# A change to a kernel

A Trainium2 kernel in raw Bass. Each change is traced through the code before it is run; then its result is given, and at the end why.

## The inputs

From the reference program:

~~~python
kernel_name = 'mk_seq_preln_d2_jaxref_r8_6cfa47'
~~~

The reference program's inputs, by name, type and shape:

~~~text
L0_attn_x: float32 [2, 1024, 256]
L0_attn_w_qkv: float32 [768, 256]
L0_attn_w_proj: float32 [256, 256]
L0_attn_b_proj: float32 [256]
L0_ffn_Wg: float32 [2, 256]
L0_ffn_W0a: float32 [512, 256]
L0_ffn_b0a: float32 [512]
L0_ffn_W0b: float32 [256, 512]
L0_ffn_b0b: float32 [256]
L0_ffn_W1a: float32 [512, 256]
L0_ffn_b1a: float32 [512]
L0_ffn_W1b: float32 [256, 512]
L0_ffn_b1b: float32 [256]
L1_attn_Wq: float32 [256, 2048]
L1_attn_bq: float32 [2048]
L1_attn_Wk: float32 [256, 2048]
L1_attn_bk: float32 [2048]
L1_attn_Wv: float32 [256, 2048]
L1_attn_bv: float32 [2048]
L1_attn_Wo: float32 [2048, 256]
L1_attn_bo: float32 [256]
L1_ffn_w1: float32 [1024, 256]
L1_ffn_b1: float32 [1024]
L1_ffn_w2: float32 [256, 1024]
L1_ffn_b2: float32 [256]
~~~

## The kernel

This version passes the check below. Parts that the changes do not touch are left out, as marked.

~~~python
from contextlib import ExitStack
import concourse.bass as bass
from concourse import mybir
from concourse.alu_op_type import AluOpType as ALU
ACT = mybir.ActivationFunctionType
AX = mybir.AxisListType
F32 = mybir.dt.float32
F32R = mybir.dt.float32r
P = 128
B, T, C = 2, 1024, 256
TB = T // P
NT = B * TB
CH = C // P
G = 512
NG = B * T // G
TPG = G // P
EPS_LN = 1e-5
H0, D0 = 8, 32
HPH = P // D0
VW = D0 + 1
NW = P + HPH
EPS_A = 1e-15
H1, D1 = 16, 128
SCALE = float(D1) ** -0.5
QH = 4
QUADS = H1 // QH
KB = B + B * CH
XW = C + 2
F0, F1 = 512, 1024
FT = 4
UNITS = 2 * NG
def hidden(k, g, e):
    return [("H", k, g, e, f) for f in range(FT)]
def outputs(k, g, e):
    return [("Y", k, g, e, q) for q in range(2)]
def weave(main, *extra):
    plan = []
    for n, item in enumerate(main):
        plan.append(item)
        plan += extra[n] if n < len(extra) else []
    return plan
def make_plan():
    plan = [("S", 0, 0), ("W", "qkv"), ("N", 0, 0), ("T", 0, 0), ("S", 0, 1), ("kv", 0), ("N", 0, 1), ("kv", 1), ("vk", 0),
            ("T", 0, 1), ("kv", 2), ("vk", 1), ("kv", 3), ("vk", 2), ("q", 0), ("S", 0, 2), ("kv", 4), ("vk", 3), ("q", 1),
            ("kv", 5), ("vk", 4), ("N", 0, 2), ("q", 2), ("kv", 6), ("vk", 5), ("q", 3), ("kv", 7), ("vk", 6),
            ("T", 0, 2), ("vk", 7), ("S", 0, 3), ("kv", 8), ("bd", 0), ("kv", 9), ("vk", 8), ("N", 0, 3), ("W", "proj")]
    plan += weave([("kv", 10), ("vk", 9), ("kv", 11), ("vk", 10), ("kv", 12), ("vk", 11), ("kv", 13),
                   ("vk", 12), ("kv", 14), ("vk", 13), ("kv", 15), ("vk", 14)],
                  [("nd", 0)], [("T", 0, 3), ("W", "wg"), ("nd", 1)], [("W", "w0a")], [("nd", 2)],
                  [("W", "w0b")], [("nd", 3)], [("OT", 0), ("W", "w1a"), ("nd", 4)], [("pr", 0), ("W", "w1b"), ("nd", 5)],
                  [("pr", 1)], [("S", 1, 0), ("nd", 6)], [("N", 1, 0)], [("nd", 7)])
    plan += [("T", 1, 0), ("vk", 15), ("q", 4), ("bd", 1), ("q", 5), ("OT", 1), ("q", 6), ("q", 7)]
    plan += weave(hidden(1, 0, 0), [("gate", 0), ("pr", 2)], [("mk", 0), ("pr", 3), ("S", 1, 1)], [("nd", 8)],
                  [("mb", 0), ("nd", 9)])
    plan += weave(hidden(1, 0, 1), [("nd", 10), ("N", 1, 1)], [("nd", 11)], [("OT", 2), ("nd", 12)],
                  [("nd", 13), ("T", 1, 1)])
    plan += weave(outputs(1, 0, 0), [("pr", 4), ("nd", 14)], [("pr", 5), ("nd", 15)])
    plan += weave(hidden(1, 1, 0), [("OT", 3), ("gate", 1), ("S", 1, 2)], [("pr", 6)], [("N", 1, 2)], [("pr", 7), ("mk", 1), ("mb", 1)])
    plan += weave(outputs(1, 0, 1), [("S", 1, 3)], [("wo", 0)])
    plan += weave(hidden(1, 1, 1), [("T", 1, 2)], [], [("wo", 1)], [("wo", 2), ("gate", 2)])
    plan += weave(outputs(1, 1, 0), [("N", 1, 3)], [("wo", 3)])
    plan += weave(hidden(1, 2, 0), [], [], [], [("mk", 2), ("mb", 2), ("wo", 4)])
    plan += weave(outputs(1, 1, 1), [("S", 2, 0)])
    plan += weave(hidden(1, 2, 1), [("T", 1, 3)], [("N", 2, 0)], [("wo", 5)], [("gate", 3)])
    plan += weave(outputs(1, 2, 0), [("R", 2, 0)], [("S", 2, 1)])
    plan += weave(hidden(1, 3, 0), [("wo", 6)], [("N", 2, 1)], [], [("mk", 3), ("mb", 3)])
    plan += weave(outputs(1, 2, 1), [("wo", 7)], [("R", 2, 1)])
    plan += weave(hidden(1, 3, 1), [("S", 2, 2)], [], [], [("N", 2, 2), ("ws",)])
    plan += weave(outputs(1, 3, 0), [("R", 2, 2)], [("gr", 0)])
    plan += weave(outputs(1, 3, 1), [], [("S", 2, 3), ("gr", 1), ("N", 2, 3), ("qw", "k", 0), ("evG", 0), ("evR", 0)])
    plan += [("gr", 2), ("R", 2, 3), ("qw", "v", 0), ("gr", 3), ("qw", "q", 0), ("evG", 1), ("kb", 0, 0), ("kb", 0, 1)]
    plan += weave([("kb", 0, i) for i in range(2, KB)], [("evR", 1)], [], [("fa", 0)], [("qw", "k", 1)])
    between = {0: [[("fa", 3)], [("fs",)], [("ft", 0)], [("ft", 1)]], 1: [[("ft", 2)], [("ft", 3)], [("ft", 4)], [("S", 3, 0)]],
               2: [[("ft", 5)], [], [("ft", 6)], [("ft", 7)]]}
    for Q in range(QUADS):
        plan += [("s", Q, 0), ("s", Q, 1)]
        if Q < QUADS - 1:
            bt = between[Q]
            extra = {0: [("fa", 1)], 1: [], 2: [("N", 3, 0)]}[Q], {0: [("fa", 2)], 1: [], 2: [("T", 3, 0)]}[Q]
            plan += [("z", Q, 0), ("kb", Q + 1, 0), ("p", Q, 0), ("z", Q, 1)] + extra[0] + [("kb", Q + 1, 1)]
            plan += extra[1] + [("p", Q, 1), ("t", Q, 0), ("kb", Q + 1, 2), ("z", Q, 2), ("t", Q, 1)]
            plan += [("qw", "q", Q + 1)] + bt[0] + [("z", Q, 3), ("kb", Q + 1, 3), ("o", Q, 0)] + bt[1]
            plan += [("qw", "v", Q + 1), ("kb", Q + 1, 4)] + bt[2] + [("kb", Q + 1, 5)]
            plan += ([("qw", "k", Q + 2)] if Q + 2 < QUADS else []) + [("o", Q, 1)] + bt[3]
    h = hidden(3, 0, 0)
    plan += [("z", 3, 0), ("p", 3, 0), h[0], ("z", 3, 1), ("t", 3, 0), ("p", 3, 1), ("z", 3, 2), h[1], ("t", 3, 1), h[2],
             ("z", 3, 3), ("S", 3, 2), ("o", 3, 0), h[3], ("o", 3, 1), ("N", 3, 2)]
    plan += weave(hidden(3, 0, 1), [], [], [("T", 3, 2)])
    plan += outputs(3, 0, 0)
    plan += weave(hidden(3, 2, 0), [("S", 3, 1)], [], [("N", 3, 1)])
    plan += outputs(3, 0, 1)
    plan += weave(hidden(3, 2, 1), [("T", 3, 1)], [("S", 3, 3)])
    plan += weave(outputs(3, 2, 0), [("N", 3, 3)])
    plan += hidden(3, 1, 0) + outputs(3, 2, 1)
    plan += weave(hidden(3, 1, 1), [("T", 3, 3)])
    plan += outputs(3, 1, 0) + hidden(3, 3, 0) + outputs(3, 1, 1) + hidden(3, 3, 1) + outputs(3, 3, 0) + outputs(3, 3, 1)
    return plan
PLAN = make_plan()
assert len(set(PLAN)) == len(PLAN)
assert [i[1:] for i in PLAN if i[0] == "S"] == [i[1:] for i in PLAN if i[0] == "N"]
AT = {item: n for n, item in enumerate(PLAN)}
def earlier(kind, item, **fixed):
    return sum(1 for n in PLAN[:AT[item]] if n[0] == kind and all(n[int(k[1:])] == v for k, v in fixed.items()))
def turn(item):
    return earlier("T", item) + earlier("OT", item)
def transformer(nc, x_in, wqkv, wproj, bproj, wg, w0a, b0a, w0b, b0b, w1a, b1a, w1b, b1b,
                wq, wk, wv, wo, bk, bqc, bvc, bo, f1, fb1, f2, fb2, ident_in, out):
    with ExitStack() as ctx:
        def place(name, shape, dt, at):
            where = (at[0] + 31) // 32 * 32
            size = 4
            for n in shape[1:]:
                size *= n
            at[0] = where + size
            return nc.alloc_sbuf_tensor_at(name, shape, dt, offset=where)
        def sem(name):
            return ctx.enter_context(nc.semaphore(name))
# ... lines 118 to 159 left out
        def ffn_buffers(tag, at):
            hf, hh, hl = place(f"hf{tag}", [P, 2, G], F32, at), [], []
            for e in range(2):
                hh.append(place(f"hh{tag}{e}", [P, FT, G], F32R, at))
                hl.append(place(f"hl{tag}{e}", [P, FT, G], F32R, at))
            return hf, hh, hl
# ... lines 166 to 177 left out
        BD = place("BD", [P, CH, NW], F32, lin)
# ... lines 179 to 196 left out
        S = place("S", [P, QH, B, D1], F32, ovr)
# ... lines 198 to 228 left out
        FF = {1: ff0, 3: ff1}
        ps = ctx.enter_context(nc.psum_tensor("ps", [P, 8, 512], F32))
# ... lines 231 to 238 left out
        xT_filled, xT_hi, xT_lo = sem("xT_filled"), sem("xT_hi"), sem("xT_lo")
# ... lines 240 to 258 left out
        gr_filled, gr_hi, gr_lo = sem("gram_filled"), sem("gram_hi"), sem("gram_lo")
# ... lines 260 to 264 left out
        s_filled, s_ready, s_max, s_neg = sem("s_filled"), sem("s_ready"), sem("s_max"), sem("s_neg")
# ... lines 266 to 269 left out
        def wait(eng, s, v):
            if v > 0:
                eng.wait_ge(s, v)
        def f32(ap):
            return ap.bitcast(F32)
        def x_final(k, g):
            if k == 0:
                return x_in_s[g], 16
            if k == 1:
                return x1_added, 2 * (g + 1)
            if k == 2:
                return y_added[1], 2 * (unit_of(1, g, 1) + 1)
            return o_added, QUADS * (1 + g % 2)
        def unit_of(k, g, e):
            return earlier("H", ("H", k, g, e, 0), _1=k) // FT
        def ring_free(k, g):
            n = earlier("N", ("N", k, g)) - 2
            if n < 0:
                return xn_ready, 0
            k2, g2 = [i[1:] for i in PLAN if i[0] == "N"][n]
            if k2 == 2:
                return xr_lo, g2 + 1
            return xT_filled, CH * (turn(("T", k2, g2)) + 1)
        def buffers_free(eng, k, u):
            if k == 1 and u == 0:
                for w in wshape:
                    eng.wait_ge(w0_lo[w], 1)
            if k == 3 and u == 0:
                for w in "kqv":
                    eng.wait_ge(w_lo[w], QUADS)
                eng.wait_ge(b_filled, KB * QUADS)
            if k == 3 and u == 1:
                eng.wait_ge(s_filled, 2 * QUADS)
                eng.wait_ge(z_filled, QH * QUADS)
        def bias_turn(k, g):
            return sum(1 for n in PLAN[:AT[("N", k, g)] + 1] if n[0] == "N" and n[1] != 1)
        def slot(k, g):
            return earlier("N", ("N", k, g)) % 2
        def span(g):
            return slice(g % 2 * G, (g % 2 + 1) * G)
        def gram_bank(b):
            return 4 if b == 0 else 0
        def key_bank(Q, i):
            return (6 if Q == 0 else 0) + i % 2
        block = ctx.enter_context(nc.Block())
        @block.sync
        def _(sp):
            xv = x_in.rearrange("b (p t) c -> p b t c", p=P)
            def load_x(g):
                sp.dma_start(x[:, g * TPG:(g + 1) * TPG, :],
                             xv[:, g // 2, g % 2 * TPG:(g % 2 + 1) * TPG, :]).then_inc(x_in_s[g], 16)
            load_x(0)
            sp.dma_start(ident[:], ident_in).then_inc(id_in, 16)
            sp.dma_start(raw0["qkv"][:], wqkv.rearrange("(c p) n -> p c n", p=P)).then_inc(w0_in["qkv"], 16)
            load_x(1)
            sp.dma_start(rows0[:, 0, :], bproj.partition_broadcast(P)).then_inc(cst_in, 16)
            load_x(2)
            load_x(3)
            sp.dma_start(raw0["proj"][:], wproj.rearrange("(c p) n -> p c n", p=P)).then_inc(w0_in["proj"], 16)
            sp.dma_start(wgs[:], wg.rearrange("(c p) n -> p c n", p=P)).then_inc(cst_in, 16)
            for dst, src in ((b0as[:], b0a), (b1as[:], b1a), (fb1s[:], fb1), (bqcs[:], bqc), (bvcs[:], bvc),
                             (rows0[:, 1, :], b0b.partition_broadcast(P)), (rows0[:, 2, :], b1b.partition_broadcast(P)),
                             (rows1[:, 0, :], bo.partition_broadcast(P)), (rows1[:, 1, :], fb2.partition_broadcast(P))):
                sp.dma_start(dst, src).then_inc(cst_in, 16)
            for k, src in (("w0a", w0a), ("w0b", w0b), ("w1a", w1a), ("w1b", w1b)):
                sp.dma_start(raw0[k][:], src.rearrange("(c p) n -> p c n", p=P)).then_inc(w0_in[k], 16)
# ... lines 336 to 338 left out
            def load_quad(k, Q):
                w = {"q": wq, "k": wk, "v": wv}[k]
                wait(sp, w_lo[k], Q)
                sp.dma_start(raw[k][:], w.rearrange("(c p) n -> p c n", p=P)[:, :, Q * 512:(Q + 1) * 512])\
                  .then_inc(raw_in[k], 16)
# ... lines 344 to 364 left out
        def _(pool):
# ... lines 366 to 368 left out
            for item in PLAN:
                kind, *at = item
                if kind == "W":
                    k, = at
                    pool.wait_ge(w0_hi[k], 1)
                    if k == "wg":
                        nc.gpsimd.tensor_tensor(wgp[:, :, 2:4], wgs[:], f32(wgp[:, :, 0:2]),
                                                ALU.subtract).then_inc(w0_lo[k], 1)
                    else:
                        nc.gpsimd.tensor_tensor(wl0[k][:], raw0[k][:], f32(wh0[k][:]),
                                                ALU.subtract).then_inc(w0_lo[k], 1)
                elif kind == "S":
                    n = earlier("S", item)
                    pool.wait_ge(var_ready, n + 1)
                    nc.gpsimd.tensor_tensor(rstd[:, n % 2, :], vare[:, n % 2, :], mhalf[:],
                                            ALU.pow).then_inc(rstd_ready, 1)
                elif kind == "N" and at[0] != 1:
                    k, g = at
                    n = earlier("N", item)
                    if n == 0:
                        pool.wait_ge(cst_in, 16 * 11)
                    pool.wait_ge(xn_ready, TPG * (n + 1))
                    row = {0: rows0[:, 0:1, :], 2: rows1[:, 0:1, :], 3: rows1[:, 1:2, :]}[k]
                    xs = x[:, g * TPG:(g + 1) * TPG, :]
                    nc.gpsimd.tensor_tensor(xs, xs, row.to_broadcast([P, TPG, C]), ALU.add).then_inc(biased, 1)
                elif kind == "H":
                    k, g, e, f = at
                    u = unit_of(k, g, e)
                    i = FT * u + f
                    hf, hh, hl = FF[k]
                    if f == 0:
# ... lines 400 to 402 left out
                    nc.gpsimd.tensor_tensor(hl[u % 2][:, f, :], hf[:, i % 2, :], f32(hh[u % 2][:, f, :]),
                                            ALU.subtract).then_inc(h_lo[k], 1)
                elif kind == "wo":
                    t, = at
                    pool.wait_ge(wo_hi, t + 1)
                    nc.gpsimd.tensor_tensor(wol[:, t, :], woraw[:, t, :], f32(woh[:, t, :]),
                                            ALU.subtract).then_inc(wo_lo, 1)
                elif kind == "R":
                    k, g = at
# ... lines 412 to 414 left out
                    nc.gpsimd.tensor_tensor(xrl[g // 2][:, tiles, 0:C], xn[:, n * TPG:(n + 1) * TPG, :],
                                            f32(xrh[g // 2][:, tiles, 0:C]), ALU.subtract).then_inc(xr_lo, 1)
                elif kind == "qw":
                    k, Q = at
                    pool.wait_ge(w_hi[k], Q + 1)
                    nc.gpsimd.tensor_tensor(wl[k][:], raw[k][:], f32(wh[k][:]), ALU.subtract).then_inc(w_lo[k], 1)
                elif kind == "kb" and at[1] < B * CH:
                    Q, i = at
# ... lines 423 to 425 left out
                    nc.gpsimd.tensor_tensor(Bl[:, b, c, :], Bf[:, n % 2, :], f32(Bh[:, b, c, :]),
                                            ALU.subtract).then_inc(b_lo, 1)
                elif kind == "z":
                    Q, h = at
                    n = QH * Q + h
                    pool.wait_ge(z_hi, n + 1)
                    nc.gpsimd.tensor_tensor(Zl[:, h, :, :], Zf[:, n % 2, :].rearrange("p (b c) -> p b c", b=B),
                                            f32(Zh[:, h, :, :]), ALU.subtract).then_inc(z_lo, 1)
        @block.scalar
        def _(act):
            act.wait_ge(ones_set, 2)
            nc.scalar.activation(ones[:], onesf[:], ACT.Copy).then_inc(ones_set, 1)
            for item in PLAN:
                kind, *at = item
                if kind == "W":
                    k, = at
                    if k == "wg":
                        act.wait_ge(cst_in, 16 * 11)
                        nc.scalar.activation(wgp[:, :, 0:2], wgs[:], ACT.Copy).then_inc(w0_hi[k], 1)
                    else:
                        act.wait_ge(w0_in[k], 16)
                        nc.scalar.activation(wh0[k][:], raw0[k][:], ACT.Copy).then_inc(w0_hi[k], 1)
                elif kind in ("T", "OT"):
                    n = turn(item)
                    for c in range(CH):
                        act.wait_ge(xT_filled, CH * n + c + 1)
                        if kind == "T":
                            k, g = at
                            if k == 3 and g // 2 == 1:
                                act.wait_ge(f_tern, 2 * FT)
                            dst = xTh[g // 2][:, c, span(g)]
                        else:
                            wait(act, pr_filled, 2 * at[0])
                            dst = Oh[:, c, :]
                        nc.scalar.activation(dst, ps[:, 6 + c, :], ACT.Copy).then_inc(xT_hi, 1)
                elif kind == "kv":
                    i, = at
                    act.wait_ge(kv_filled, i + 1)
                    wait(act, kv_used, i - 1)
                    nc.scalar.activation(Kh[:, i % 2, :], ps[:, i % 2, 0:C], ACT.Relu)
                    nc.scalar.activation(Vh0[:, i % 2, :, 0:D0],
                                         ps[:, i % 2, C:2 * C].rearrange("p (h d) -> p h d", d=D0),
                                         ACT.Copy).then_inc(kv_hi, 1)
                elif kind == "q":
                    i, = at
                    h, ch = i % 4 // 2, i % 2
                    act.wait_ge(q_filled, i + 1)
                    nc.scalar.activation(Qh[:, h, ch * G:(ch + 1) * G], ps[:, 4 + i % 2, :], ACT.Relu).then_inc(q_hi, 1)
                elif kind == "bd":
                    act.wait_ge(bd_done, at[0] + 1)
                    nc.scalar.activation(BDh[:], BD[:], ACT.Copy).then_inc(bd_hi, 1)
                elif kind == "H":
                    k, g, e, f = at
# ... lines 479 to 490 left out
                elif kind == "wo":
                    t, = at
                    act.wait_ge(pr_filled, NT // 2)
                    act.wait_ge(wo_in, 32)
                    nc.scalar.activation(woh[:, t, :], woraw[:, t, :], ACT.Copy).then_inc(wo_hi, 1)
                elif kind == "R":
                    k, g = at
                    n = slot(k, g)
                    act.wait_ge(xn_ready, TPG * (earlier("N", ("N", k, g)) + 1))
                    act.wait_ge(h_filled[1], FT * (unit_of(1, g // 2 * 2 + 1, 1) + 1))
                    nc.scalar.activation(xrh[g // 2][:, g % 2 * TPG:(g % 2 + 1) * TPG, 0:C],
                                         xn[:, n * TPG:(n + 1) * TPG, :], ACT.Copy).then_inc(xr_hi, 1)
                elif kind == "ws":
                    act.wait_ge(ws_filled, 1)
                    nc.scalar.activation(wosum[:], ps[:, 4, :].rearrange("p (s c) -> p s c", s=2),
                                         ACT.Copy).then_inc(ws_read, 1)
                elif kind == "evR":
                    b, = at
                    for c in range(CH):
                        nc.scalar.activation(Rh[:, c, :, b, :],
                                             ps[:, gram_bank(b) + 2 + c, :].rearrange("p (s c) -> p s c", s=2),
                                             ACT.Copy).then_inc(gr_hi, 1)
                elif kind == "evG":
                    b, = at
                    act.wait_ge(gr_filled, b + 1)
                    for c in range(CH):
                        nc.scalar.activation(Gh[:, b, c, :], ps[:, gram_bank(b) + c, 0:C], ACT.Copy).then_inc(gr_hi, 1)
                    if b == B - 1:
                        act.wait_ge(sx_ready, B * CH)
                        nc.scalar.activation(sxh[:], sx[:].rearrange("p c (b a) -> p c b a", a=1).to_broadcast([P, CH, B, P]),
                                             ACT.Copy).then_inc(sx_hi, 1)
                elif kind == "qw":
                    k, Q = at
# ... lines 524 to 527 left out
                    wait(act, used, n)
                    nc.scalar.activation(wh[k][:], raw[k][:], ACT.Copy).then_inc(w_hi[k], 1)
                elif kind == "kb" and at[1] < B * CH:
                    Q, i = at
                    n = B * CH * Q + i
                    act.wait_ge(b_taken, KB * Q + i + 1)
                    wait(act, s_filled, 2 * Q)
                    nc.scalar.activation(Bh[:, i // CH, i % CH, :], Bf[:, n % 2, :], ACT.Copy).then_inc(b_hi, 1)
                elif kind == "s":
                    Q, a = at
# ... lines 538 to 542 left out
                elif kind == "z":
# ... lines 544 to 547 left out
                    nc.scalar.activation(Zh[:, h, :, :], Zf[:, n % 2, :].rearrange("p (b c) -> p b c", b=B),
                                         ACT.Copy).then_inc(z_hi, 1)
                elif kind == "t":
                    Q, a = at
                    act.wait_ge(t_filled, 2 * Q + a + 1)
                    wait(act, o_filled, 2 * (Q - 1) + a + 1)
                    nc.scalar.activation(PTh[:, a, :, :, :], ps[:, 6 + a, :].rearrange("p (h b q) -> p h b q", h=2, b=B),
                                         ACT.Copy).then_inc(pt_hi, 1)
                elif kind == "fa":
                    j, = at
# ... lines 558 to 563 left out
        def _(dve):
            chain = [0]
            def link(ins):
                chain[0] += 1
                ins.then_inc(dve_chain, 1)
                dve.wait_ge(dve_chain, chain[0])
# ... lines 570 to 575 left out
            for item in PLAN:
# ... lines 577 to 590 left out
                elif kind == "N":
# ... lines 592 to 594 left out
                    wait(dve, *ring_free(k, g))
                    if k == 3 and slot(k, g) == 1:
                        dve.wait_ge(f_tern, 2 * FT)
                    for i in range(TPG):
                        nc.vector.tensor_scalar(xn[:, (n % 2) * TPG + i, :], x[:, g * TPG + i, :],
                                                mv[:, n % 2, i, 0:1], rstd[:, n % 2, i:i + 1],
                                                ALU.subtract, ALU.mult).then_inc(xn_ready, 1)
                elif kind in ("T", "OT"):
                    n = turn(item)
                    for c in range(CH):
                        dve.wait_ge(xT_hi, CH * n + c + 1)
                        if kind == "T":
                            hi, lo = (m[at[1] // 2][:, c, span(at[1])] for m in (xTh, xTl))
                        else:
                            hi, lo = Oh[:, c, :], Ol[:, c, :]
                        nc.vector.tensor_tensor(lo, ps[:, 6 + c, :], f32(hi), ALU.subtract).then_inc(xT_lo, 1)
                elif kind == "kv":
                    i, = at
                    dve.wait_ge(kv_hi, i + 1)
                    nc.vector.scalar_tensor_tensor(Kl[:, i % 2, :], ps[:, i % 2, 0:C], 0.0, f32(Kh[:, i % 2, :]),
                                                   ALU.max, ALU.subtract)
                    nc.vector.tensor_tensor(Vl0[:, i % 2, :, 0:D0],
                                            ps[:, i % 2, C:2 * C].rearrange("p (h d) -> p h d", d=D0),
                                            f32(Vh0[:, i % 2, :, 0:D0]), ALU.subtract).then_inc(kv_lo, 1)
                elif kind == "q":
                    i, = at
                    h, ch = i % 4 // 2, i % 2
                    dve.wait_ge(q_hi, i + 1)
                    nc.vector.scalar_tensor_tensor(Ql[:, h, ch * G:(ch + 1) * G], ps[:, 4 + i % 2, :], 0.0,
                                                   f32(Qh[:, h, ch * G:(ch + 1) * G]),
                                                   ALU.max, ALU.subtract).then_inc(q_lo, 1)
                elif kind == "bd":
                    b, = at
# ... lines 628 to 636 left out
                    dve.wait_ge(bd_hi, b + 1)
                    nc.vector.tensor_tensor(BDl[:], BD[:], f32(BDh[:]), ALU.subtract).then_inc(bd_lo, 1)
                elif kind == "nd":
                    t, = at
                    dve.wait_ge(nd_filled, t + 1)
                    if t % TPG == 0 and t >= 2 * TPG:
                        dve.wait_ge(xT_filled, CH * (turn(("OT", t // TPG - 2)) + 1))
                    nd = ps[:, 5, 0:CH * NW].rearrange("p (h n) -> p h n", h=CH)
                    wait(dve, o_norm, t)
# ... lines 646 to 712 left out
                elif kind == "evR":
                    b, = at
                    for c in range(CH):
                        dve.wait_ge(gr_hi, 2 * CH * b + CH + c + 1)
                        nc.vector.tensor_tensor(Rl[:, c, :, b, :],
                                                ps[:, gram_bank(b) + 2 + c, :].rearrange("p (s c) -> p s c", s=2),
                                                f32(Rh[:, c, :, b, :]), ALU.subtract).then_inc(gr_lo, 1)
                elif kind == "evG":
                    b, = at
                    dve.wait_ge(gr_filled, b + 1)
                    for c in range(CH):
                        dve.wait_ge(gr_hi, 2 * CH * b + c + 1)
                        nc.vector.tensor_copy(sx[:, c, b:b + 1], ps[:, gram_bank(b) + c, C:C + 1]).then_inc(sx_ready, 1)
                        nc.vector.tensor_tensor(Gl[:, b, c, :], ps[:, gram_bank(b) + c, 0:C], f32(Gh[:, b, c, :]),
                                                ALU.subtract).then_inc(gr_lo, 1)
                    if b == B - 1:
                        dve.wait_ge(sx_hi, 1)
                        nc.vector.tensor_tensor(sxl[:], sx[:].rearrange("p c (b a) -> p c b a", a=1).to_broadcast([P, CH, B, P]),
                                                f32(sxh[:]), ALU.subtract).then_inc(sx_lo, 1)
                elif kind == "kb":
                    Q, i = at
                    if Q == 0 and i == 0:
                        dve.wait_ge(bk_in, 16)
                    dve.wait_ge(b_filled, KB * Q + i + 1)
                    row = bkr[:, Q * 512:(Q + 1) * 512]
                    bank = ps[:, key_bank(Q, i), :]
                    if i >= B * CH:
                        wait(dve, s_ready, 2 * Q)
                        nc.vector.scalar_tensor_tensor(ksum[:, i - B * CH, :], row, float(T), bank, ALU.mult,
                                                       ALU.add).then_inc(b_taken, 1)
# ... lines 743 to 748 left out
                elif kind == "s":
                    Q, a = at
                    n = 2 * Q + a
                    dve.wait_ge(s_filled, n + 1)
                    dve.wait_ge(b_taken, KB * (Q + 1))
                    wait(dve, t_filled, n - 1)
                    for h in (2 * a, 2 * a + 1):
                        last = nc.vector.scalar_tensor_tensor(
                            S[:, h, :, :], ksum[:, :, h * D1:(h + 1) * D1], bqcs[:, Q * QH + h:Q * QH + h + 1],
                            ps[:, 2 + a, h % 2 * B * D1:(h % 2 + 1) * B * D1].rearrange("p (b n) -> p b n", b=B),
                            ALU.mult, ALU.add)
                    last.then_inc(s_ready, 1)
                    hs = slice(2 * a, 2 * a + 2)
                    dve.wait_ge(s_ready, n + 1)
                    nc.vector.reduce_max(mx[:, hs, :], S[:, hs, :, :], AX.X).then_inc(s_max, 1)
                    dve.wait_ge(s_max, n + 1)
# ... lines 765 to 786 left out
                elif kind == "t":
                    Q, a = at
                    dve.wait_ge(pt_hi, 2 * Q + a + 1)
                    nc.vector.tensor_tensor(PTl[:, a, :, :, :], ps[:, 6 + a, :].rearrange("p (h b q) -> p h b q", h=2, b=B),
                                            f32(PTh[:, a, :, :, :]), ALU.subtract).then_inc(pt_lo, 1)
                elif kind == "o":
                    Q, a = at
# ... lines 794 to 805 left out
                elif kind == "ft":
# ... lines 807 to 815 left out
                    nc.vector.scalar_tensor_tensor(t, r, thr[:, i:i + 1], below, ALU.is_gt,
                                                   ALU.subtract).then_inc(f_tern, 1)
        @block.tensor
        def _(pe):
            mm = nc.tensor.matmul
            def product(dst, terms):
                for i, (a, b) in enumerate(terms):
                    last = mm(dst, a, b, start=(i == 0), stop=(i == len(terms) - 1))
                return last
            def three(ah, al, bh, bl):
                return [(ah, bh), (ah, bl), (al, bh)]
            def x_tile(t):
                s = slice(t % TB * P, (t % TB + 1) * P)
                return [(xTh[t // TB][:, c, s], xTl[t // TB][:, c, s]) for c in range(CH)]
            pe.wait_ge(id_in, 16)
            pe.wait_ge(ones_set, 3)
            for item in PLAN:
                kind, *at = item
                if kind in ("T", "OT"):
                    n = turn(item)
                    if kind == "T":
                        rows, done, src, r = xn_ready, TPG * earlier("N", ("N", *at)), xn, slot(*at)
                        wait(pe, o_added, earlier("o", item))
                    else:
                        rows, done, src, r = o_norm, TPG * at[0], on, at[0] % 2
                    for c in range(CH):
                        wait(pe, xT_lo, CH * (n - 1) + c + 1)
                        for t in range(TPG):
                            pe.wait_ge(rows, done + t + 1)
                            last = nc.tensor.transpose(ps[:, 6 + c, t * P:(t + 1) * P],
                                                       src[:, r * TPG + t, c * P:(c + 1) * P], ident[:])
                        last.then_inc(xT_filled, 1)
                elif kind == "kv":
                    i, = at
                    if i == 0:
                        pe.wait_ge(w0_lo["qkv"], 1)
                    if i % TPG == 0:
                        pe.wait_ge(xT_lo, CH * (turn(("T", 0, i // TPG)) + 1))
                    wait(pe, kv_lo, i - 1)
                    terms = []
                    for c, (xh_, xl_) in enumerate(x_tile(i)):
                        terms += three(xh_, xl_, wh0["qkv"][:, c, C:3 * C], wl0["qkv"][:, c, C:3 * C])
# ... lines 858 to 871 left out
                elif kind == "q":
# ... lines 873 to 875 left out
                    if i % 2 == 0:
                        wait(pe, x1_added, earlier("pr", item))
                    else:
                        wait(pe, o_norm, earlier("nd", item))
                        wait(pe, mask_ready, earlier("gate", item))
                    if i % 4 == 0 and b:
                        pe.wait_ge(o_norm, TB * b)
                    if h == 0:
                        pe.wait_ge(xT_lo, CH * (turn(("T", 0, 2 * b + ch)) + 1))
                    terms = []
                    for c in range(CH):
# ... lines 887 to 889 left out
                elif kind == "nd":
# ... lines 891 to 894 left out
                    wait(pe, o_norm, t)
                    wait(pe, mask_ready, earlier("gate", item))
                    s = slice(t % TB * P, (t % TB + 1) * P)
                    for h in range(CH):
# ... lines 899 to 901 left out
                elif kind == "pr":
                    i, = at
                    if i == 0:
                        pe.wait_ge(w0_lo["proj"], 1)
                    pe.wait_ge(xT_lo, CH * (turn(("OT", i // 2)) + 1))
                    pe.wait_ge(q_lo, earlier("q", item))
                    wait(pe, x1_added, i)
                    for tt in range(2):
# ... lines 910 to 915 left out
                elif kind == "gate":
                    g, = at
                    if g == 0:
                        pe.wait_ge(w0_lo["wg"], 1)
                    pe.wait_ge(xT_lo, CH * (turn(("T", 1, g)) + 1))
                    wait(pe, o_norm, earlier("nd", item))
                    wait(pe, q_lo, earlier("q", item))
                    wait(pe, mask_ready, g)
                    for t in range(TPG):
# ... lines 925 to 929 left out
                elif kind == "H":
                    k, g, e, f = at
                    u = unit_of(k, g, e)
                    i = FT * u + f
                    pe.wait_ge(xT_lo, CH * (turn(("T", k, g)) + 1))
                    if u < 2 and f == 0:
                        if k == 1:
                            pe.wait_ge(w0_lo[("w0a", "w1a")[e]], 1)
                            pe.wait_ge(kv_lo, NT)
                        else:
                            pe.wait_ge(f_tern, 2 * FT)
                            pe.wait_ge(b_taken, KB * QUADS)
                    wait(pe, h_act[k], i - 1)
                    terms = []
# ... lines 944 to 952 left out
                elif kind == "Y":
# ... lines 954 to 957 left out
                    if u < 2 and q == 0:
# ... lines 959 to 961 left out
                        else:
                            pe.wait_ge(s_ready, 2 * QUADS)
                    wait(pe, y_added[k], 2 * (u - 1) + q + 1)
                    for tt in range(2):
# ... lines 966 to 984 left out
                elif kind == "gr":
# ... lines 986 to 989 left out
                    if g == 0:
                        pe.wait_ge(ws_read, 1)
                        pe.wait_ge(mask_ready, NG)
                        pe.wait_ge(xT_lo, CH * (turn(("T", 1, NG - 1)) + 1))
                    if g == 2:
                        pe.wait_ge(h_act[1], FT * UNITS)
                        pe.wait_ge(y_added[1], 2 * UNITS)
                    for t in range(g * TPG, (g + 1) * TPG):
                        i = t % TB
                        for c in range(CH):
                            cs = slice(c * P, (c + 1) * P)
                            for bank, rh, rl, w in ((gram_bank(b) + c, xrh[b][:, i, :], xrl[b][:, i, :], XW),
                                                    (gram_bank(b) + 2 + c, woh[:, i, :], wol[:, i, :], 2 * C)):
                                for n, (a, r) in enumerate(three(xrh[b][:, i, cs], xrl[b][:, i, cs], rh, rl)):
                                    last = mm(ps[:, bank, 0:w], a, r, start=(i == 0 and n == 0),
                                              stop=(i == TB - 1 and n == 2))
                    if g % 2:
                        last.then_inc(gr_filled, 1)
                elif kind == "kb":
                    Q, i = at
                    n = KB * Q + i
                    if Q == 0:
                        pe.wait_ge(gr_lo, 2 * CH if i < CH else 3 * CH)
                    if i == 0:
                        pe.wait_ge(w_lo["k"], Q + 1)
                    if n == B * CH:
                        pe.wait_ge(sx_lo, 1)
                    wait(pe, b_taken, n - 1)
                    terms = []
                    for c in range(CH):
                        if i >= B * CH:
                            a = (sxh[:, c, i - B * CH, :], sxl[:, c, i - B * CH, :])
                        else:
                            b, cs = i // CH, slice(i % CH * P, (i % CH + 1) * P)
                            a = (Gh[:, b, c, cs], Gl[:, b, c, cs])
                        terms += three(*a, wh["k"][:, c, :], wl["k"][:, c, :])
                    product(ps[:, key_bank(Q, i), :], terms).then_inc(b_filled, 1)
                elif kind == "s":
                    Q, a = at
                    n = 2 * Q + a
                    pe.wait_ge(b_lo, B * CH * (Q + 1))
                    pe.wait_ge(w_lo["q"], Q + 1)
                    wait(pe, s_ready, n - 1)
                    for h in (2 * a, 2 * a + 1):
                        hs = slice(h * D1, (h + 1) * D1)
                        terms = []
                        for c in range(CH):
                            terms += three(wh["q"][:, c, hs], wl["q"][:, c, hs], Bh[:, :, c, hs], Bl[:, :, c, hs])
                        last = product(ps[:, 2 + a, h % 2 * B * D1:(h % 2 + 1) * B * D1], terms)
                    last.then_inc(s_filled, 1)
                elif kind == "z":
                    Q, h = at
                    n = QH * Q + h
                    pe.wait_ge(w_lo["v"], Q + 1)
                    if n == 0:
                        pe.wait_ge(gr_lo, 2 * CH * B)
                    wait(pe, z_ready, n - 1)
                    wait(pe, thr_ready, earlier("fs", item))
                    hs = slice(h * D1, (h + 1) * D1)
                    terms = []
# ... lines 1050 to 1053 left out
                elif kind == "t":
# ... lines 1055 to 1057 left out
                    wait(pe, o_added, n - 1)
                    wait(pe, xT_lo, CH * turn(item))
                    for i in range(2 * B):
                        last = nc.tensor.transpose(ps[:, 6 + a, i * D1:(i + 1) * D1], S[:, 2 * a + i // B, i % B, :], ident[:])
# ... lines 1062 to 1072 left out
                elif kind == "fs":
                    pe.wait_ge(f_abs, 4)
                    pe.wait_ge(z_ready, (earlier("z", item) - 1) // 2 * 2 + 1)
                    mm(ps[:, 4, 0:4], onesf[:], asum[:], start=True, stop=True).then_inc(f_sum, 1)
def kernel(**inputs):
# ... lines 1078 to 1097 left out
    for name, v in arrays.items():
        data[f"in_{name}"] = np.ascontiguousarray(v)
        args.append(nc.dram_tensor(f"in_{name}", v.shape, mybir.dt.from_np(v.dtype), kind="ExternalInput").ap())
    args.append(nc.dram_tensor("out", (B, T, C), F32, kind="ExternalOutput").ap())
# ... lines 1102 to 1104 left out
~~~

## The check

Each version is built for the chip and then run in the instruction-level simulator with its race detector on. The run must end, and the outputs must be finite and agree with the reference within bounds. A version can fail by a data race, a semaphore race, a deadlock, NaN or inf, wrong values, a read of memory that it has not written, or a refusal by the build. The simulator fills memory that was never written with NaN and refuses most reads of bytes that still belong to an earlier tile.

## Change 1, to the kernel above

~~~diff
--- before.py
+++ after.py
@@ -43,7 +43,7 @@
     plan = [("S", 0, 0), ("W", "qkv"), ("N", 0, 0), ("T", 0, 0), ("S", 0, 1), ("kv", 0), ("N", 0, 1), ("kv", 1), ("vk", 0),
             ("T", 0, 1), ("kv", 2), ("vk", 1), ("kv", 3), ("vk", 2), ("q", 0), ("S", 0, 2), ("kv", 4), ("vk", 3), ("q", 1),
             ("kv", 5), ("vk", 4), ("N", 0, 2), ("q", 2), ("kv", 6), ("vk", 5), ("q", 3), ("kv", 7), ("vk", 6),
-            ("T", 0, 2), ("vk", 7), ("S", 0, 3), ("kv", 8), ("bd", 0), ("kv", 9), ("vk", 8), ("N", 0, 3), ("W", "proj")]
+            ("T", 0, 2), ("vk", 7), ("kv", 8), ("S", 0, 3), ("bd", 0), ("kv", 9), ("vk", 8), ("N", 0, 3), ("W", "proj")]
     plan += weave([("kv", 10), ("vk", 9), ("kv", 11), ("vk", 10), ("kv", 12), ("vk", 11), ("kv", 13),
                    ("vk", 12), ("kv", 14), ("vk", 13), ("kv", 15), ("vk", 14)],
                   [("nd", 0)], [("T", 0, 3), ("W", "wg"), ("nd", 1)], [("W", "w0a")], [("nd", 2)],
@@ -51,9 +51,9 @@
                   [("pr", 1)], [("S", 1, 0), ("nd", 6)], [("N", 1, 0)], [("nd", 7)])
     plan += [("T", 1, 0), ("vk", 15), ("q", 4), ("bd", 1), ("q", 5), ("OT", 1), ("q", 6), ("q", 7)]
     plan += weave(hidden(1, 0, 0), [("gate", 0), ("pr", 2)], [("mk", 0), ("pr", 3), ("S", 1, 1)], [("nd", 8)],
-                  [("mb", 0), ("nd", 9)])
+                  [("nd", 9)])
     plan += weave(hidden(1, 0, 1), [("nd", 10), ("N", 1, 1)], [("nd", 11)], [("OT", 2), ("nd", 12)],
-                  [("nd", 13), ("T", 1, 1)])
+                  [("nd", 13), ("T", 1, 1), ("mb", 0)])
     plan += weave(outputs(1, 0, 0), [("pr", 4), ("nd", 14)], [("pr", 5), ("nd", 15)])
     plan += weave(hidden(1, 1, 0), [("OT", 3), ("gate", 1), ("S", 1, 2)], [("pr", 6)], [("N", 1, 2)], [("pr", 7), ("mk", 1), ("mb", 1)])
     plan += weave(outputs(1, 0, 1), [("S", 1, 3)], [("wo", 0)])
@@ -69,32 +69,33 @@
     plan += weave(outputs(1, 3, 0), [("R", 2, 2)], [("gr", 0)])
     plan += weave(outputs(1, 3, 1), [], [("S", 2, 3), ("gr", 1), ("N", 2, 3), ("qw", "k", 0), ("evG", 0), ("evR", 0)])
     plan += [("gr", 2), ("R", 2, 3), ("qw", "v", 0), ("gr", 3), ("qw", "q", 0), ("evG", 1), ("kb", 0, 0), ("kb", 0, 1)]
-    plan += weave([("kb", 0, i) for i in range(2, KB)], [("evR", 1)], [], [("fa", 0)], [("qw", "k", 1)])
-    between = {0: [[("fa", 3)], [("fs",)], [("ft", 0)], [("ft", 1)]], 1: [[("ft", 2)], [("ft", 3)], [("ft", 4)], [("S", 3, 0)]],
-               2: [[("ft", 5)], [], [("ft", 6)], [("ft", 7)]]}
+    plan += weave([("kb", 0, i) for i in range(2, KB)], [], [("evR", 1)], [("fa", 0)], [("qw", "k", 1)])
+    between = {0: [[("fa", 3)], [], [], [("fs",), ("ft", 0), ("ft", 1)]], 1: [[("ft", i)] for i in range(2, 6)],
+               2: [[("ft", 6)], [("ft", 7)], [("S", 3, 0)], [("N", 3, 0), ("T", 3, 0)]]}
     for Q in range(QUADS):
         plan += [("s", Q, 0), ("s", Q, 1)]
         if Q < QUADS - 1:
             bt = between[Q]
-            extra = {0: [("fa", 1)], 1: [], 2: [("N", 3, 0)]}[Q], {0: [("fa", 2)], 1: [], 2: [("T", 3, 0)]}[Q]
-            plan += [("z", Q, 0), ("kb", Q + 1, 0), ("p", Q, 0), ("z", Q, 1)] + extra[0] + [("kb", Q + 1, 1)]
-            plan += extra[1] + [("p", Q, 1), ("t", Q, 0), ("kb", Q + 1, 2), ("z", Q, 2), ("t", Q, 1)]
+            extra = [("fa", 1), ("fa", 2)] * (Q == 0)
+            plan += [("z", Q, 0), ("kb", Q + 1, 0)] + extra + [("p", Q, 0), ("z", Q, 1), ("kb", Q + 1, 1)]
+            plan += [("p", Q, 1), ("t", Q, 0), ("kb", Q + 1, 2), ("z", Q, 2), ("t", Q, 1)]
             plan += [("qw", "q", Q + 1)] + bt[0] + [("z", Q, 3), ("kb", Q + 1, 3), ("o", Q, 0)] + bt[1]
             plan += [("qw", "v", Q + 1), ("kb", Q + 1, 4)] + bt[2] + [("kb", Q + 1, 5)]
             plan += ([("qw", "k", Q + 2)] if Q + 2 < QUADS else []) + [("o", Q, 1)] + bt[3]
     h = hidden(3, 0, 0)
-    plan += [("z", 3, 0), ("p", 3, 0), h[0], ("z", 3, 1), ("t", 3, 0), ("p", 3, 1), ("z", 3, 2), h[1], ("t", 3, 1), h[2],
-             ("z", 3, 3), ("S", 3, 2), ("o", 3, 0), h[3], ("o", 3, 1), ("N", 3, 2)]
+    plan += [("z", 3, 0), ("p", 3, 0), ("z", 3, 1), ("t", 3, 0), ("p", 3, 1), ("z", 3, 2), h[0], ("t", 3, 1), h[1],
+             ("z", 3, 3), ("S", 3, 2), ("o", 3, 0), h[2], h[3], ("o", 3, 1), ("N", 3, 2)]
     plan += weave(hidden(3, 0, 1), [], [], [("T", 3, 2)])
-    plan += outputs(3, 0, 0)
+    plan += [("B", 3, 0)] + outputs(3, 0, 0)
     plan += weave(hidden(3, 2, 0), [("S", 3, 1)], [], [("N", 3, 1)])
-    plan += outputs(3, 0, 1)
-    plan += weave(hidden(3, 2, 1), [("T", 3, 1)], [("S", 3, 3)])
+    plan += outputs(3, 0, 1) + [("B", 3, 2)]
+    plan += weave(hidden(3, 2, 1), [("T", 3, 1)], [], [], [("S", 3, 3)])
     plan += weave(outputs(3, 2, 0), [("N", 3, 3)])
-    plan += hidden(3, 1, 0) + outputs(3, 2, 1)
+    plan += hidden(3, 1, 0) + [("B", 3, 1)] + outputs(3, 2, 1)
     plan += weave(hidden(3, 1, 1), [("T", 3, 3)])
-    plan += outputs(3, 1, 0) + hidden(3, 3, 0) + outputs(3, 1, 1) + hidden(3, 3, 1) + outputs(3, 3, 0) + outputs(3, 3, 1)
-    return plan
+    plan += outputs(3, 1, 0) + hidden(3, 3, 0) + [("B", 3, 3)] + outputs(3, 1, 1) + hidden(3, 3, 1)
+    plan += outputs(3, 3, 0) + outputs(3, 3, 1)
+    return weave(plan, *([("B", *item[1:])] if item[0] == "N" and item[1] in (0, 2) else [] for item in plan))
 PLAN = make_plan()
 assert len(set(PLAN)) == len(PLAN)
 assert [i[1:] for i in PLAN if i[0] == "S"] == [i[1:] for i in PLAN if i[0] == "N"]
@@ -302,13 +303,15 @@
                 eng.wait_ge(s_filled, 2 * QUADS)
                 eng.wait_ge(z_filled, QH * QUADS)
         def bias_turn(k, g):
-            return sum(1 for n in PLAN[:AT[("N", k, g)] + 1] if n[0] == "N" and n[1] != 1)
+            return earlier("B", ("B", k, g)) + 1
         def slot(k, g):
             return earlier("N", ("N", k, g)) % 2
         def span(g):
             return slice(g % 2 * G, (g % 2 + 1) * G)
         def gram_bank(b):
             return 4 if b == 0 else 0
+        def turn_bank(item):
+            return 2 if item == ("T", 3, 0) else 6
         def key_bank(Q, i):
             return (6 if Q == 0 else 0) + i % 2
         block = ctx.enter_context(nc.Block())
@@ -382,9 +385,9 @@
                     pool.wait_ge(var_ready, n + 1)
                     nc.gpsimd.tensor_tensor(rstd[:, n % 2, :], vare[:, n % 2, :], mhalf[:],
                                             ALU.pow).then_inc(rstd_ready, 1)
-                elif kind == "N" and at[0] != 1:
+                elif kind == "B":
                     k, g = at
-                    n = earlier("N", item)
+                    n = earlier("N", ("N", k, g))
                     if n == 0:
                         pool.wait_ge(cst_in, 16 * 11)
                     pool.wait_ge(xn_ready, TPG * (n + 1))
@@ -457,7 +460,7 @@
                         else:
                             wait(act, pr_filled, 2 * at[0])
                             dst = Oh[:, c, :]
-                        nc.scalar.activation(dst, ps[:, 6 + c, :], ACT.Copy).then_inc(xT_hi, 1)
+                        nc.scalar.activation(dst, ps[:, turn_bank(item) + c, :], ACT.Copy).then_inc(xT_hi, 1)
                 elif kind == "kv":
                     i, = at
                     act.wait_ge(kv_filled, i + 1)
@@ -607,7 +610,7 @@
                             hi, lo = (m[at[1] // 2][:, c, span(at[1])] for m in (xTh, xTl))
                         else:
                             hi, lo = Oh[:, c, :], Ol[:, c, :]
-                        nc.vector.tensor_tensor(lo, ps[:, 6 + c, :], f32(hi), ALU.subtract).then_inc(xT_lo, 1)
+                        nc.vector.tensor_tensor(lo, ps[:, turn_bank(item) + c, :], f32(hi), ALU.subtract).then_inc(xT_lo, 1)
                 elif kind == "kv":
                     i, = at
                     dve.wait_ge(kv_hi, i + 1)
@@ -835,6 +838,7 @@
                     n = turn(item)
                     if kind == "T":
                         rows, done, src, r = xn_ready, TPG * earlier("N", ("N", *at)), xn, slot(*at)
+                        wait(pe, s_ready, earlier("s", item))
                         wait(pe, o_added, earlier("o", item))
                     else:
                         rows, done, src, r = o_norm, TPG * at[0], on, at[0] % 2
@@ -842,7 +846,7 @@
                         wait(pe, xT_lo, CH * (n - 1) + c + 1)
                         for t in range(TPG):
                             pe.wait_ge(rows, done + t + 1)
-                            last = nc.tensor.transpose(ps[:, 6 + c, t * P:(t + 1) * P],
+                            last = nc.tensor.transpose(ps[:, turn_bank(item) + c, t * P:(t + 1) * P],
                                                        src[:, r * TPG + t, c * P:(c + 1) * P], ident[:])
                         last.then_inc(xT_filled, 1)
                 elif kind == "kv":
@@ -1008,7 +1012,7 @@
                 elif kind == "kb":
                     Q, i = at
                     n = KB * Q + i
-                    if Q == 0:
+                    if Q == 0 and i < B * CH:
                         pe.wait_ge(gr_lo, 2 * CH if i < CH else 3 * CH)
                     if i == 0:
                         pe.wait_ge(w_lo["k"], Q + 1)
@@ -1029,7 +1033,9 @@
                     n = 2 * Q + a
                     pe.wait_ge(b_lo, B * CH * (Q + 1))
                     pe.wait_ge(w_lo["q"], Q + 1)
+                    pe.wait_ge(gr_lo, 2 * CH * B)
                     wait(pe, s_ready, n - 1)
+                    wait(pe, xT_lo, CH * turn(item))
                     for h in (2 * a, 2 * a + 1):
                         hs = slice(h * D1, (h + 1) * D1)
                         terms = []
~~~

### Trace

1. Hunks in the diff's order.
 - Plan head: `("S", 0, 3)` moves behind `("kv", 8)` (x, mv, vare, rstd).
 - `("mb", 0)` moves from before `("nd", 9)` to behind `("T", 1, 1)`.
 - Attention plan: `evR 1` goes behind `kb 0 3`. `fa`, `fs`, `ft`, `S/N/T 3 0` and the H items of `(3, 0, 0)` are re-placed. New "B" items carry the bias add; `S 3 3` moves.
 - `bias_turn` counts B items (semaphore `biased`). `turn_bank` gives 2 for `("T", 3, 0)`, else 6.
 - Pool: the add to x runs at "B" instead of "N".
 - ACT, DVE, PE: T/OT use `turn_bank(item) + c`, and PE T gains a wait on `s_ready`.
 - PE `kb`: the `gr_lo` wait is limited to `i < B * CH`.
 - PE `s`: waits on `gr_lo` 8 and `xT_lo` are added.

2. Plan consistency. The first check is the assert on S against N order. For k = 3, S runs 0, 2, 1, 3 and N runs 0, 2, 1, 3. Moving `S 0 3` and `S 3 3` leaves both sequences unchanged. For uniqueness, `ft` is 0,1 then 2..5 then 6,7; `fa` is 0, 1, 2, 3; `fs` appears once. B for k = 0 and 2 comes from the last `weave`, one after each N, and B for k = 3 is written once per g. `weave` gets one list per plan item, so placement is exact. Both asserts hold.

3. Early moves. `S 0 3` still precedes `N 0 3`, and `bd 0` is the item it now directly precedes. Pool waits `var_ready` n + 1 in the same S order. Slot n % 2 = 1 was last used by `S 0 1`, whose `N 0 1` is long past on DVE. This closes.

4. `mb 0`. Its body is left out. It stays behind `mk 0` and `N 1 0`, ahead of `outputs(1, 0, 0)` and of `mk 1`. Could PE wait for it through `mask_ready`? `nd 8` waits `mask_ready` 1 after `gate 0`, and in the old plan `nd 8` came before `mb 0`; had mb made that increment, DVE at `nd 8` would have waited on PE while mb stood behind it. So the increment must come before `nd 8`, and `mk 0` keeps its place. No printed wait moves in front of its producer.

5. B on Pool. `n = earlier("N", ("N", k, g))` with `pool.wait_ge(xn_ready, TPG * (n + 1))` keeps the x write behind all four DVE reads. First trip: N(0,0), n = 0, value 4, plus the `cst_in` wait 176. Last: N(3,3), n = 15, value 64. `biased` is raised only by Pool, in B order: B(0,0) gives 1, B(2,3) gives 8, B(3,0) 9, B(3,2) 10, B(3,1) 11, B(3,3) 12. `bias_turn` returns those values. The old count gave the same numbers, as N order for k = 3 is also 0, 2, 1, 3.
 Can a Y add run ahead of its bias or deadlock? B(3,0) precedes `outputs(3, 0, 0)`, B(3,2) precedes `hidden(3, 2, 1)` and the outputs of (3,2), B(3,1) follows `hidden(3, 1, 0)` and precedes the outputs of (3,1), and B(3,3) precedes `outputs(3, 3, 0)`. Every wait therefore looks backwards in PLAN. Pool at B stands only behind H items that precede those Y items. The DVE lines that call `bias_turn` are partly left out; a call for k = 1 would have had no bias behind it in either version. S(3,g) reads x before N(3,g) and is thus ordered too. B(3,0) touches only group 0's tiles, which no later S reads.

6. `evR 1` and the banks. `gram_bank(1)` = 0, so evR 1 reads banks 2 and 3, and `s` writes `2 + a`. Formerly DVE took evR 1 before `kb 3`, so `b_lo` 4 implied it. Now `kb 3` comes first, so `b_lo` 4 no longer does. Does `s 0 0` overwrite R before it is read? `pe.wait_ge(gr_lo, 2 * CH * B)` is 8: evG0 2, evR0 4, evG1 6, evR1 8, all by DVE in that order. Each DVE subtraction itself waits for the ACT copy through `gr_hi`, so both readers are finished.
 Does kb still hold? For i = 0,1, `gr_lo` 4 frees banks 6 and 7 of gram 0; for 2,3, 6 covers Gl of batch 1. For i = 4,5 the wait falls away, but PE has already passed 6 at i = 3, and i = 4 waits `sx_lo`. ACT reaches evR 1 behind `evG 1`, which waited `gr_filled` 2. No item before evR 1 needs 8: kb 4 waits `b_taken` 3 and `sx_lo`, so no cycle arises.

7. T(3,0) in banks 2 and 3. Turn is 4 + 4 + 4 = 12. It sits after `o 2 1` and before `s 3 0`. Prior users of the banks are `s 2 0` and `s 2 1`; PE waits `s_ready` 6, raised by the second DVE operation of `s 2 1`, after both PSUM reads on that FIFO queue. The reductions that follow read S, not PSUM. Then PE waits `xn_ready` per tile, and writes bank 2 + c, 512 columns of fp32, exactly 2 KiB. ACT waits `xT_filled` 25 and 26 and copies; DVE waits `xT_hi` 25 and 26 and subtracts from the same `turn_bank`. The two readers are in sequence per bank, so no collision as the Trainium skill describes for a bank shared by two engines.
 Does `s 3 0` write too early? `wait(pe, xT_lo, CH * turn(item))` is 2 * 13 = 26, both banks drained. For Q = 0..2 it is 24, met already. kb at Q > 0 uses banks 0 and 1, and t uses 6 and 7, so neither meets T(3,0). `fs` uses bank 4. T(3,2), turn 13, goes back to bank 6 with `o_added` 8 awaited; its added `s_ready` 8 lies behind it in PLAN.

8. Inputs of T(3,0). `S 3 0` needs `o_added` 4; it now stands after `o 2 0`, later than before. `N 3 0` has index 12, slot 0; `ring_free` points at N(2,2) and `xr_lo` 3. PE reads slot 0 after `xn_ready` 49..52. `o 2` lies behind, and T's `o_added` 6 refers to earlier items.

9. `fs`, `ft`, `fa`. `fs` sees four earlier z, so `z_ready` 3, the last even one sharing bank 4; same as before. `z 1 0` waits `thr_ready` 1, and DVE's fs precedes it in PLAN. `f_abs` 4 needs fa 0..3, all before fs. `ft 7` lies in Q = 2, before `h[0]`, so `f_tern` 8 is reachable. The bodies of fa and most of ft are left out; they keep their relative order.

10. H items of (3,0,0). `h[0]`, `h[1]` and `h[2]` move later, all four still after T(3,0); `xT_lo` 26 and `b_taken` 24 are earlier items. `h[2]` waits `h_act` 1, raised for `h[0]`. Buffers still wait on `w_lo` 4 and `b_filled` 24; unit numbers are unchanged.

11. Weighing. No fault is found. The riskiest access is T(3,0) into banks 2 and 3, closed by `wait(pe, s_ready, earlier("s", item))` before it and `xT_lo` 26 after it. Next is the later evR 1, closed by `gr_lo` 8 in `s`. The residual doubt is the left-out bodies of mb, fa and Y. The forecast is a pass.

Verdict before the run: it passes the check (chance of passing: 90 in 100).

### Result

The version passed the check.

## Why change 1 passed

A near version failed with a data race:

~~~text
PsumBankConflict: PSUM bank conflict (core 0): PE WRITE(ps) and the earlier DVE READ(ps) both use PSUM bank 2, partitions 0-31, and nothing orders them: the earlier instruction is DVE instruction #449 and engine PE is only synchronized with DVE instructions through #448.
Prior Instruction I-1976 : DVE TensorTensor wait:S[gram_hi]>=7 out=[dt.float32r@Rl_127_set+256:[[2048, 128], [512, 2], [1, 256]]] in=[dt.float32@ps_set+1024:[[4096, 128], [1, 512]], dt.float32@Rh_126_set+256:[[2048, 128], [512, 2], [1, 256]]] op=AluOpType.subtract  update:S[gram_lo]++1
[cut]
~~~

From that version to this one (the hunks that bear on the fault; 10 others are left out):

~~~diff
--- before.py
+++ after.py
@@ -71,11 +71,11 @@
     plan += [("gr", 2), ("R", 2, 3), ("qw", "v", 0), ("gr", 3), ("qw", "q", 0), ("evG", 1), ("kb", 0, 0), ("kb", 0, 1)]
     plan += weave([("kb", 0, i) for i in range(2, KB)], [], [("evR", 1)], [("fa", 0)], [("qw", "k", 1)])
-    between = {0: [[("fa", 3)], [], [], [("fs",), ("ft", 0), ("ft", 1)]], 1: [[("ft", 2)], [("ft", 3)], [("ft", 4)], [("S", 3, 0)]],
-               2: [[("ft", 5)], [], [("ft", 6)], [("ft", 7)]]}
+    between = {0: [[("fa", 3)], [], [], [("fs",), ("ft", 0), ("ft", 1)]], 1: [[("ft", i)] for i in range(2, 6)],
+               2: [[("ft", 6)], [("ft", 7)], [("S", 3, 0)], [("N", 3, 0), ("T", 3, 0)]]}
     for Q in range(QUADS):
-        plan += [("s", Q, 0)] + [("N", 3, 0)] * (Q == 2) + [("s", Q, 1)]
+        plan += [("s", Q, 0), ("s", Q, 1)]
         if Q < QUADS - 1:
             bt = between[Q]
-            extra = {0: [("fa", 1), ("fa", 2)], 1: [], 2: [("T", 3, 0)]}[Q]
+            extra = [("fa", 1), ("fa", 2)] * (Q == 0)
             plan += [("z", Q, 0), ("kb", Q + 1, 0)] + extra + [("p", Q, 0), ("z", Q, 1), ("kb", Q + 1, 1)]
             plan += [("p", Q, 1), ("t", Q, 0), ("kb", Q + 1, 2), ("z", Q, 2), ("t", Q, 1)]
@@ -1030,5 +1034,7 @@
                     pe.wait_ge(b_lo, B * CH * (Q + 1))
                     pe.wait_ge(w_lo["q"], Q + 1)
+                    pe.wait_ge(gr_lo, 2 * CH * B)
                     wait(pe, s_ready, n - 1)
+                    wait(pe, xT_lo, CH * turn(item))
                     for h in (2 * a, 2 * a + 1):
                         hs = slice(h * D1, (h + 1) * D1)
~~~

The easiest place to break was the order between `("evR", 1)` and `("s", 0, 0)`. `gram_bank(1)` is 0, so evR of batch 1 reads PSUM banks 2 and 3, and `s` writes bank `2 + a`.

In the kernel before the change, DVE took `("evR", 1)` before `("kb", 0, 3)`. PE's wait for `b_lo` 4 in `s` therefore also covered both reads. With evR behind `("kb", 0, 3)`, `b_lo` 4 no longer covers them. PE's other waits there, including `b_taken` 4 at `kb` 5, reach no further than that item. The `z` wait for `gr_lo` 8 comes after `s`.

The near version has the moved evR but lacks the new line. Its message names DVE #449, which waits `gram_hi` 7 (4 + 2 + 0 + 1): evR 1 at c = 0, reading bank 2. PE is synchronized only through #448, likely the DVE add of `kb` 3. The PE writer is cut from the message; it is likely a matmul of `("s", 0, 0)`.

`pe.wait_ge(gr_lo, 2 * CH * B)` asks for 8, which counts evG 0, evR 0, evG 1 and evR 1 at two each, so both reads are over. The deciding rule, that a PE write must be ordered after another engine's read of the same bank and partitions, comes from the message; the PSUM page of the Trainium skill states the same hazard.

On a chip. No chip run of this version is shown, and a pass in the simulator leaves that open.

The trace in hindsight. The forecast was right. Step 6 decided it: it saw that `b_lo` 4 had stopped covering evR 1 and closed the gap with `gr_lo` 8, which is the line the near run lacked. Step 5 is false in "Pool at B stands only behind H items": Pool also has S items in front, such as `("S", 3, 1)` before `("B", 3, 2)` and `("S", 3, 3)` before `("B", 3, 3)`, and z items earlier still. Its conclusion stands, since those also precede the Y items in PLAN. Steps 4, 5 and 9 rested partly on the left-out bodies of mb, Y, fa and ft; the pass settles those doubts for the simulator. The counts 24, 26, `s_ready` 6 and `xn_ready` 49 to 52 recount correctly.

To carry over. When a plan item that drains PSUM banks moves behind an item whose semaphore had covered it, check that the next writer of those banks waits on a count that includes the drain itself.
